# Attention phase: the row-maximum transpose (NM) moves to the next turn, with its DMA block, and the last probability-times-value group and its copy-out move along the unit order

A Trainium2 kernel in raw Bass, reviewed for correctness before it was run.

## The reference

~~~python
import numpy as np
import jax
import jax.numpy as jnp
def _softmax(x, axis=-1):
    return jax.nn.softmax(x, axis=axis)
def _gelu(x):
    return jax.nn.gelu(x, approximate=True)
def _silu(x):
    return jax.nn.silu(x)
def _sigmoid(x):
    return jax.nn.sigmoid(x)
def _layernorm(x, axis=-1, eps=1e-05):
    m = jnp.mean(x, axis=axis, keepdims=True)
    v = jnp.var(x, axis=axis, keepdims=True)
    return (x - m) / jnp.sqrt(v + eps)
def _scatter_add(tgt, idx, src, axis=0):
    return tgt.at[idx].add(src)
def _segment_sum(src, seg, n):
    return jax.ops.segment_sum(src, seg, n)
kernel_name = 'mk_macaron_d1_jaxref_r8_9ff5e4'
def setup_inputs(seed: int=0):
    np.random.seed(seed)
    _w = jnp.asarray
    def _L0_attn_setup():
        import jax, jax.numpy as jnp
        import numpy as np
        import math
        D_MODEL = 128
        N_HEADS = 16
        HEAD_DIM = D_MODEL // N_HEADS
        LAMBDA_INIT = 0.8 - 0.6 * math.exp(-0.3 * 0)
        EPS = 1e-06
        def _rope_cache(seq_len, head_dim, dtype):
            half = head_dim // 2
            inv_freq = 1.0 / 10000.0 ** (jnp.arange(half, dtype=jnp.float32) / max(half, 1))
            ang = jnp.arange(seq_len, dtype=jnp.float32)[:, None] * inv_freq[None, :]
            return (jnp.cos(ang).astype(dtype)[None, None], jnp.sin(ang).astype(dtype)[None, None])
        def _apply_rope(x, cos, sin):
            half = x.shape[-1] // 2
            x1, x2 = (x[..., :half], x[..., half:])
            return jnp.concatenate([x1 * cos - x2 * sin, x1 * sin + x2 * cos], axis=-1)
        key = jax.random.key(seed)
        ks = jax.random.split(key, 16)
        B, S, D = (2, 256, D_MODEL)
        s = 0.02
        return {'x': jax.random.normal(ks[0], (B, S, D), jnp.float32), 'Wq': jax.random.normal(ks[1], (2 * D, D), jnp.float32) * s, 'bq': jnp.zeros((2 * D,), jnp.float32), 'Wk': jax.random.normal(ks[2], (2 * D, D), jnp.float32) * s, 'bk': jnp.zeros((2 * D,), jnp.float32), 'Wv': jax.random.normal(ks[3], (D, D), jnp.float32) * s, 'bv': jnp.zeros((D,), jnp.float32), 'Wo': jax.random.normal(ks[4], (D, D), jnp.float32) * s, 'bo': jnp.zeros((D,), jnp.float32), 'head_norm_w': jnp.ones((N_HEADS, HEAD_DIM), jnp.float32), 'lq1': jax.random.normal(ks[5], (N_HEADS, HEAD_DIM), jnp.float32) * 0.1, 'lk1': jax.random.normal(ks[6], (N_HEADS, HEAD_DIM), jnp.float32) * 0.1, 'lq2': jax.random.normal(ks[7], (N_HEADS, HEAD_DIM), jnp.float32) * 0.1, 'lk2': jax.random.normal(ks[8], (N_HEADS, HEAD_DIM), jnp.float32) * 0.1}
    _L0_attn_in = _L0_attn_setup()
    def _L0_ffn_setup():
        import jax, jax.numpy as jnp
        import numpy as np
        DIM = 128
        NUM_EXPERTS = 8
        ACTIVE_EXPERTS = 2
        EXPERT_DIM = 256
        key = jax.random.key(seed)
        k1, k2, k3, k4 = jax.random.split(key, 4)
        x = jax.random.normal(k1, (1, 256, DIM), dtype=jnp.float32)
        gate_w = jax.random.normal(k2, (NUM_EXPERTS, DIM), dtype=jnp.float32) * 0.02
        balance_bias = jnp.zeros((NUM_EXPERTS,), dtype=jnp.float32)
        w1 = jax.random.normal(k3, (NUM_EXPERTS, EXPERT_DIM, DIM), dtype=jnp.float32) * 0.02
        w2 = jax.random.normal(k4, (NUM_EXPERTS, DIM, EXPERT_DIM), dtype=jnp.float32) * 0.02
        return {'x': x, 'gate_w': gate_w, 'balance_bias': balance_bias, 'w1': w1, 'w2': w2}
    _L0_ffn_in = _L0_ffn_setup()
    _d = {'L0_attn_x': _L0_attn_in['x'], 'L0_attn_Wq': _L0_attn_in['Wq'], 'L0_attn_bq': _L0_attn_in['bq'], 'L0_attn_Wk': _L0_attn_in['Wk'], 'L0_attn_bk': _L0_attn_in['bk'], 'L0_attn_Wv': _L0_attn_in['Wv'], 'L0_attn_bv': _L0_attn_in['bv'], 'L0_attn_Wo': _L0_attn_in['Wo'], 'L0_attn_bo': _L0_attn_in['bo'], 'L0_attn_head_norm_w': _L0_attn_in['head_norm_w'], 'L0_attn_lq1': _L0_attn_in['lq1'], 'L0_attn_lk1': _L0_attn_in['lk1'], 'L0_attn_lq2': _L0_attn_in['lq2'], 'L0_attn_lk2': _L0_attn_in['lk2'], 'L0_ffn_gate_w': _L0_ffn_in['gate_w'], 'L0_ffn_balance_bias': _L0_ffn_in['balance_bias'], 'L0_ffn_w1': _L0_ffn_in['w1'], 'L0_ffn_w2': _L0_ffn_in['w2']}
    _x0 = _d['L0_attn_x']
    _d['L0_attn_x'] = jax.random.normal(jax.random.fold_in(jax.random.key(seed), 1), (32, 256, 128), dtype=_x0.dtype)
    del _x0
    return _d
def reference(L0_attn_x, L0_attn_Wq, L0_attn_bq, L0_attn_Wk, L0_attn_bk, L0_attn_Wv, L0_attn_bv, L0_attn_Wo, L0_attn_bo, L0_attn_head_norm_w, L0_attn_lq1, L0_attn_lk1, L0_attn_lq2, L0_attn_lk2, L0_ffn_gate_w, L0_ffn_balance_bias, L0_ffn_w1, L0_ffn_w2):
    def _L0_attn_ref(x, Wq, bq, Wk, bk, Wv, bv, Wo, bo, head_norm_w, lq1, lk1, lq2, lk2):
        import jax, jax.numpy as jnp
        import numpy as np
        import math
        D_MODEL = 128
        N_HEADS = 16
        HEAD_DIM = D_MODEL // N_HEADS
        LAMBDA_INIT = 0.8 - 0.6 * math.exp(-0.3 * 0)
        EPS = 1e-06
        def _rope_cache(seq_len, head_dim, dtype):
            half = head_dim // 2
            inv_freq = 1.0 / 10000.0 ** (jnp.arange(half, dtype=jnp.float32) / max(half, 1))
            ang = jnp.arange(seq_len, dtype=jnp.float32)[:, None] * inv_freq[None, :]
            return (jnp.cos(ang).astype(dtype)[None, None], jnp.sin(ang).astype(dtype)[None, None])
        def _apply_rope(x, cos, sin):
            half = x.shape[-1] // 2
            x1, x2 = (x[..., :half], x[..., half:])
            return jnp.concatenate([x1 * cos - x2 * sin, x1 * sin + x2 * cos], axis=-1)
        B, S, D = x.shape
        H, hd = (N_HEADS, HEAD_DIM)
        dtype = x.dtype
        q = (x @ Wq.T + bq).reshape(B, S, H, 2 * hd).transpose(0, 2, 1, 3)
        k = (x @ Wk.T + bk).reshape(B, S, H, 2 * hd).transpose(0, 2, 1, 3)
        v = (x @ Wv.T + bv).reshape(B, S, H, hd).transpose(0, 2, 1, 3)
        q1, q2 = (q[..., :hd], q[..., hd:])
        k1, k2 = (k[..., :hd], k[..., hd:])
        cos, sin = _rope_cache(S, hd, dtype)
        q1, q2 = (_apply_rope(q1, cos, sin), _apply_rope(q2, cos, sin))
        k1, k2 = (_apply_rope(k1, cos, sin), _apply_rope(k2, cos, sin))
        scale = 1.0 / math.sqrt(hd)
        s1 = jnp.einsum('bhqd,bhkd->bhqk', q1, k1) * scale
        s2 = jnp.einsum('bhqd,bhkd->bhqk', q2, k2) * scale
        causal = jnp.triu(jnp.ones((S, S), bool), k=1)
        neg = jnp.finfo(dtype).min
        s1 = jnp.where(causal, neg, s1)
        s2 = jnp.where(causal, neg, s2)
        a1 = jax.nn.softmax(s1, axis=-1)
        a2 = jax.nn.softmax(s2, axis=-1)
        lam = LAMBDA_INIT + jnp.exp(jnp.sum(lq1 * lk1, -1)) - jnp.exp(jnp.sum(lq2 * lk2, -1))
        attn = a1 - lam.astype(dtype)[None, :, None, None] * a2
        out = jnp.einsum('bhqk,bhkd->bhqd', attn, v)
        rms = jnp.mean(out * out, axis=-1, keepdims=True)
        out = out * jax.lax.rsqrt(rms + EPS)
        out = out * head_norm_w[None, :, None, :]
        out = out * (1.0 - LAMBDA_INIT)
        out = out.transpose(0, 2, 1, 3).reshape(B, S, D)
        return out @ Wo.T + bo
    def _L0_ffn_ref(x, gate_w, balance_bias, w1, w2):
        import jax, jax.numpy as jnp
        import numpy as np
        DIM = 128
        NUM_EXPERTS = 8
        ACTIVE_EXPERTS = 2
        EXPERT_DIM = 256
        B, S, D = x.shape
        T = B * S
        xf = x.reshape(T, D)
        gate_logits = jnp.einsum('td,ed->te', xf, gate_w)
        gate_scores = jax.nn.sigmoid(gate_logits + balance_bias)
        topk_scores, topk_idx = jax.lax.top_k(gate_scores, ACTIVE_EXPERTS)
        topk_scores = topk_scores / (topk_scores.sum(axis=-1, keepdims=True) + 1e-06)
        comb = jnp.zeros((T, NUM_EXPERTS), dtype=x.dtype)
        comb = comb.at[jnp.arange(T)[:, None], topk_idx].add(topk_scores)
        h = jax.nn.silu(jnp.einsum('td,ehd->teh', xf, w1))
        expert_out = jnp.einsum('teh,edh->ted', h, w2)
        out = jnp.einsum('te,ted->td', comb, expert_out)
        return out.reshape(B, S, D)
    x = L0_attn_x
    x = x + 0.5 * _L0_ffn_ref(_layernorm(x, axis=-1), L0_ffn_gate_w, L0_ffn_balance_bias, L0_ffn_w1, L0_ffn_w2)
    x = x + _L0_attn_ref(_layernorm(x, axis=-1), L0_attn_Wq, L0_attn_bq, L0_attn_Wk, L0_attn_bk, L0_attn_Wv, L0_attn_bv, L0_attn_Wo, L0_attn_bo, L0_attn_head_norm_w, L0_attn_lq1, L0_attn_lk1, L0_attn_lq2, L0_attn_lk2)
    x = x + 0.5 * _L0_ffn_ref(_layernorm(x, axis=-1), L0_ffn_gate_w, L0_ffn_balance_bias, L0_ffn_w1, L0_ffn_w2)
    return x
_drawn_inputs = setup_inputs
def setup_inputs(seed=0):
    import zlib
    import numpy as np
    out = dict(_drawn_inputs(seed))
    spreads = {'L0_attn_bq': (0.0, 0.8),
     'L0_attn_bk': (0.0, 0.8),
     'L0_attn_bv': (0.0, 0.1),
     'L0_attn_bo': (0.0, 0.1),
     'L0_attn_head_norm_w': (1.0, 0.2),
     'L0_ffn_balance_bias': (0.0, 2.0)}
    factors = {'L0_attn_Wq': 8.0,
     'L0_attn_Wk': 8.0,
     'L0_attn_lq1': 8.0,
     'L0_attn_lk1': 8.0,
     'L0_attn_lq2': 8.0,
     'L0_attn_lk2': 8.0,
     'L0_ffn_gate_w': 25.721}
    for name, (base, spread) in spreads.items():
        noise = np.random.default_rng([zlib.crc32(name.encode()), seed]).standard_normal(out[name].shape)
        drawn = base * np.exp(spread * noise) if base else spread * noise
        out[name] = jnp.asarray(drawn.astype(out[name].dtype))
    for name, factor in factors.items():
        out[name] = (out[name] * factor).astype(out[name].dtype)
    return out
~~~

## The kernel before

This version passed the check below.

Parts that the change does not touch are left out, as marked.

~~~python
import math
from contextlib import ExitStack
import numpy as np
import concourse.bass as bass
from concourse import mybir
F32 = mybir.dt.float32
F32R = mybir.dt.float32r
BF16 = mybir.dt.bfloat16
U32 = mybir.dt.uint32
ALU = mybir.AluOpType
ACT = mybir.ActivationFunctionType
AX = mybir.AxisListType
P = 128
D = 128
B, S = 32, 256
T = B * S
H, HD = 16, 8
HS = 2 * H
LAMBDA_INIT = 0.8 - 0.6 * math.exp(-0.3 * 0)
RMS_EPS = 1e-6
LN_EPS = 1e-5
SCALE = 1.0 / math.sqrt(HD)
E, EH = 8, 256
MASKED = -1e30
# ... lines 25 to 31 left out
FT = 512
FB = T // FT
FTT = FT // P
HC = E * EH // P
HE = EH // P
NX = 3
NH = 4
NUP = 2
SCALE_LAG, LOW_LAG, DOWN_LAG = 1, 2, 3
POOL_LOW = (3, 4, 5, 6, 7)
PRODUCTS = ((0, 0), (0, 1), (1, 0))
LOW_ROW = 32
# ... lines 44 to 68 left out
def ffn(nc, tag, x_in, x_out, w):
    with ExitStack() as ctx:
        def sb(name, shape, dt=F32):
            return ctx.enter_context(nc.sbuf_tensor(f"{tag}_{name}", shape, dt))
        def ps(name, shape, dt=F32):
            return ctx.enter_context(nc.psum_tensor(f"{tag}_{name}", shape, dt))
        def sem(name):
            return ctx.enter_context(nc.semaphore(f"{tag}_{name}"))
# ... lines 77 to 152 left out
        LN, GATE = 3, 13
        ON_DVE = E - len(POOL_LOW)
# ... lines 155 to 467 left out
                    ahead = b.shift(1)
                    for e in range(E):
                        if b.c == 0 and e == 0:
                            pe.wait_ge(split_low, 3)
                        if e == 2 and ahead.exists():
                            if b.c == -1:
                                pe.wait_ge(split_low, 1)
                            gate_logits(ahead)
                        spread_weight(*b.behind(e, SCALE_LAG))
                        up_product(b, e)
                        if e == 0 and ahead.exists():
                            transpose_x(ahead)
                        if e == 0 and b.exists():
                            transpose_comb(b)
                        down_product(*b.behind(e, DOWN_LAG))
                        if e == 3 and b.shift(-1).exists():
                            transpose_y(b.shift(-1))
                blocks(pe, body)
NSLOT = 3
NP = 12
TERMS = ((0, 0), (0, 1), (0, 2), (1, 0), (1, 1), (2, 0))
ROWS = len(TERMS) * HD
AUG = 52
QB = S // P
NC4 = 4
VW = 32
ORDER = [("XT", 0), ("S", 0), ("T", 6), ("QK", 0), ("S", 1), ("T", 7), ("QK", 1), ("S", 2), ("T", 8), ("S", 3), ("T", 9),
         ("S", 4), ("T", 10), ("S", 5), ("T", 11), ("S", 6), ("T", 0), ("V", 0), ("S", 7), ("NT", 0), ("T", 1),
         ("S", 8), ("NT", 1), ("T", 2), ("OT", 0), ("S", 9), ("T", 3), ("OP", 0), ("S", 10), ("T", 4), ("S", 11), ("T", 5),
         ("NM", 0)]
UNITS = {"XT": 1, "QK": 2, "V": 1, "S": 12, "T": 12, "NT": 2, "OT": 1, "OP": 1, "NM": 1}
def offset(kind, u):
    if kind == "T":
        return -1 if u < 6 else -2
    return {"XT": 1, "QK": 1, "V": 1, "S": 0, "NM": 0, "NT": -2, "OT": -3, "OP": -3}[kind]
class Turn:
    def __init__(self, r, c, looped):
        self.r, self.c, self.looped = r, c, looped
    def runs(self, off):
        return self.looped or 0 <= self.c + off < B
    def at(self, off, per=1, add=0):
        return self.r * (3 * per) + ((self.c + off) * per + add)
    def slot(self, off):
        return (self.c + off) % NSLOT
    def uses(self, off, per=1):
        return self.r * per + ((self.c + off) // NSLOT + 1) * per
def turns(engine, body, first):
    start = 4
    for i in range(first, start):
        body(Turn(0, i, False))
    n = (B - 2 - start) // NSLOT
    with engine.Fori(0, n) as r:
        for k in range(NSLOT):
            body(Turn(r, start + k, True))
    for i in range(start + NSLOT * n, B + 3):
        body(Turn(0, i, False))
def attention(nc, tag, x_in, x_out, w):
    stack_q = nc.dram_tensor(f"{tag}_stack_q", (NSLOT, 2, AUG, H, S), BF16).ap()
    stack_k = nc.dram_tensor(f"{tag}_stack_k", (NSLOT, 2, AUG, H, S), BF16).ap()
    max_rows = nc.dram_tensor(f"{tag}_max_rows", (NSLOT, 2 * 3 * H, S), BF16).ap()
    with ExitStack() as ctx:
        def sb(name, shape, dt=F32):
            return ctx.enter_context(nc.sbuf_tensor(f"{tag}_{name}", shape, dt))
        def ps(name, shape, dt=F32):
            return ctx.enter_context(nc.psum_tensor(f"{tag}_{name}", shape, dt))
        def sem(name):
            return ctx.enter_context(nc.semaphore(f"{tag}_{name}"))
# ... lines 535 to 566 left out
        parts = sb("parts", [P, 2, 3, 2 * S], BF16)
        qs = sb("qs", [2 * AUG, NSLOT, H, S], BF16)
        kd = sb("kd", [2 * AUG, NSLOT, H, 2, S], BF16)
        v = sb("v", [P, NSLOT, QB, H, VW])
        nmax = sb("nmax", [P, QB, HS])
        nmax_left = sb("nmax_left", [P, QB, HS])
        nmax_parts = sb("nmax_parts", [P, QB, 2, 3, H], BF16)
        nmax_t = sb("nmax_t", [2 * 3 * H, S], BF16)
        prob = sb("prob", [P, NP, 1024])
        o_t = sb("o_t", [P, 4, 2, S])
# ... lines 577 to 605 left out
        stack_in = [sem(f"stack_in{k}") for k in range(NSLOT)]
        max_out = sem("max_out")
        max_in = sem("max_in")
        ln_step = sem("ln_step")
        rstd_ready = sem("rstd_ready")
        xn_ready = sem("xn_ready")
        pe = {kind: sem(f"{kind}_computed") for kind in UNITS}
        read = {kind: sem(f"{kind}_read") for kind in UNITS}
        qk_ready = sem("qk_ready")
        hi_ready = sem("hi_ready")
        left_step = sem("left_step")
        mid_ready = sem("mid_ready")
        max_step = sem("max_step")
        masked = sem("masked")
        prob_ready = sem("prob_ready")
# ... lines 621 to 625 left out
        NORM = 11
        def wait_unit(engine, turn, kind, n):
            wait(engine, pe[kind], turn.at(offset(kind, n), UNITS[kind], n + 1))
        with nc.Block() as block:
            @block.sync
            def _(sp):
                def load_x(turn):
                    wait_apart(sp, xn_ready, turn.at(2 - NSLOT, 1, 1))
                    sp.dma_start(x[:, turn.slot(2)], x_in[bass.ds(turn.at(2, S), S), :]
                                 .rearrange("(t p) d -> p t d", p=P)).then_inc(x_in_s[turn.slot(2)], 16)
                load_x(Turn(0, -2, False))
                for name, dst in (("wqk", wqk), ("bqk", bqk), ("wv", wv), ("wo", wo), ("rope", rope)):
                    sp.dma_start(dst[:], w[name]).then_inc(weights_in, 16)
                for name, dst in (("bv", bv), ("bo", bo), ("norm_w", norm_w)):
                    sp.dma_start(dst[:], w[name].partition_broadcast(P)).then_inc(weights_in, 16)
                for n, name in enumerate(("lq1", "lk1", "lq2", "lk2")):
                    sp.dma_start(lam_in[:, n], w[name].partition_broadcast(P)).then_inc(weights_in, 16)
                sp.wait_ge(dve_setup, 2)
                for k in range(NSLOT):
                    for s in range(2):
                        sp.dma_start(stack_k[k, s, ROWS:ROWS + 3].rearrange("r h q -> r (h q)")
                                     .rearrange("r (p n) -> p r n", p=16), one_rows[:]).then_inc(rows_in, 16)
                        sp.dma_start(stack_k[k, s, ROWS + 3:AUG].rearrange("r h q -> r (h q)")
                                     .rearrange("r (p n) -> p r n", p=16), zero_rows[:, 0:1]).then_inc(rows_in, 16)
                        sp.dma_start(stack_q[k, s, ROWS:AUG].rearrange("r h q -> r (h q)")
                                     .rearrange("r (p n) -> p r n", p=16), zero_rows[:]).then_inc(rows_in, 16)
                def body(turn):
                    if turn.runs(2) and not (turn.c == -2 and not turn.looped):
                        load_x(turn)
                    if turn.runs(-3):
                        wait_apart(sp, read["OP"], turn.at(-4, 1, 1))
                        sp.dma_start(xr[:, turn.slot(-3)], x_in[bass.ds(turn.at(-3, S), S), :]
                                     .rearrange("(t p) d -> p t d", p=P)).then_inc(xr_in[turn.slot(-3)], 16)
                    if turn.runs(1):
                        k = turn.slot(1)
                        for n, dst in ((0, stack_q), (1, stack_k)):
                            wait_apart(sp, left_step, turn.at(1, 4, 3 + n))
                            for term, part in enumerate(t[n] for t in TERMS):
                                rows = dst[k, :, term * HD:(term + 1) * HD].rearrange("s d (pp c) q -> s (d pp) (c q)", c=2)
                                sp.dma_start(rows, parts[:, n, part]).then_inc(stack_out, 16)
                        wait_apart(sp, stack_out, turn.at(1, 16 * 2 * len(TERMS), 16 * 2 * len(TERMS)))
                        sp.wait_ge(rows_in, 16 * 6 * NSLOT)
                        wait_apart(sp, pe["T"], turn.at(1 - NSLOT, 12, 12))
                        sp.dma_start(qs[:, k], stack_q[k].rearrange("s r h q -> (s r) h q")).then_inc(stack_in[k], 16)
                        for s in range(2):
                            sp.dma_start(kd[s * AUG:(s + 1) * AUG, k, :, s, :], stack_k[k, s]).then_inc(stack_in[k], 16)
                    if turn.runs(-3):
                        wait_apart(sp, read["OP"], turn.at(-3, 1, 1))
                        wait_apart(sp, stored, turn.at(-3, 16))
                        sp.dma_start(x_out[bass.ds(turn.at(-3, S), S), :].rearrange("(t p) d -> p t d", p=P),
                                     xo[:, turn.slot(-3)]).then_inc(stored, 16)
                    if turn.runs(0):
                        k = turn.slot(0)
                        wait_apart(sp, read["NM"], turn.at(0, 1, 1))
                        sp.dma_start(max_rows[k], nmax_t[:]).then_inc(max_out, 16)
                        wait_apart(sp, max_out, turn.at(0, 16, 16))
                        for s in range(2):
                            sp.dma_start(qs[s * AUG + ROWS:s * AUG + ROWS + 3, k], max_rows[k, 3 * H * s:3 * H * (s + 1)]
                                         .rearrange("(r h) q -> r h q", r=3)).then_inc(max_in, 16)
                turns(sp, body, -1)
                sp.wait_ge(stored, 16 * B)
            @block.gpsimd
            def _(pool):
                nc.gpsimd.memset(ident[:], 0.0)
                nc.gpsimd.memset(mask[:], 0.0)
                nc.gpsimd.memset(minus_half[:], -0.5).then_inc(setup, 1)
                pool.wait_ge(setup, 1)
                nc.gpsimd.affine_select(out=ident[:], in_=ident[:], compare_op=ALU.not_equal, fill=1.0,
                                        base=0, pattern=[[-1, P]], channel_multiplier=1)
                nc.gpsimd.affine_select(out=mask[:], in_=mask[:], compare_op=ALU.is_ge, fill=MASKED,
                                        base=0, pattern=[[0, 2], [-1, P]], channel_multiplier=1).then_inc(setup, 1)
                def ln_rstd(turn):
                    wait(pool, ln_step, turn.at(2, 3, 3))
                    nc.gpsimd.tensor_tensor(rstd[:], var_eps[:], minus_half[:], ALU.pow).then_inc(rstd_ready, 1)
                def low_part(turn, n, what):
                    if not turn.runs(1):
                        return
                    if what == "sum":
                        wait(pool, read["QK"], turn.at(1, 2, n + 1))
                        wait(pool, left_step, turn.at(0, 4, n + 1))
                        nc.gpsimd.tensor_tensor(qk[:, n], turned[:, n, 0], turned[:, n, 1], ALU.add).then_inc(qk_ready, 1)
                    elif what == "less high":
                        wait(pool, hi_ready, turn.at(1, 2, n + 1))
                        nc.gpsimd.tensor_tensor(left[:, n], qk[:, n], parts[:, n, 0], ALU.subtract).then_inc(left_step, 1)
                    else:
# ... lines 711 to 728 left out
                def scaled(turn):
# ... lines 730 to 732 left out
                    wait(pool, pool_norm, turn.at(-3, 5, 3))
                    wait(pool, pe["OT"], turn.at(-4, 1, 1))
                    nc.gpsimd.tensor_tensor(o_f[:], o_n[:].rearrange("p b h d -> p b (h d)"),
                                            norm_w[:].unsqueeze(1).to_broadcast([P, QB, D]), ALU.mult).then_inc(pool_norm, 1)
                    wait(pool, xr_in[turn.slot(-3)], turn.uses(-3, 16))
                    wait(pool, read["OP"], turn.at(-4, 1, 1))
                    nc.gpsimd.tensor_tensor(xrb[:], xr[:, turn.slot(-3)], bo[:].unsqueeze(1).to_broadcast([P, QB, D]),
                                            ALU.add).then_inc(pool_norm, 1)
                pool.wait_ge(dve_setup, 6)
                pool.wait_ge(weights_in, 16 * 12)
                def body(turn):
                    for kind, u in ORDER:
                        if kind == "T" and turn.runs(offset(kind, u)):
                            causal(turn, u)
                        if kind == "T" and u >= 6:
                            low_part(turn, u % 2, ("sum", "less high", "low")[u // 2 - 3])
                        if (kind, u) == ("T", 0) and turn.runs(-3):
                            scaled(turn)
                        if (kind, u) == ("T", 4) and turn.runs(-2):
                            streams(turn)
                        if (kind, u) == ("S", 8) and turn.runs(2):
                            ln_rstd(turn)
                ln_rstd(Turn(0, -2, False))
                turns(pool, body, -1)
            @block.scalar
            def _(act):
                act.wait_ge(dve_setup, 3)
                nc.scalar.activation(ln_ms[:], y0[:], ACT.Ln).then_inc(lam_ready, 1)
                act.wait_ge(lam_sums, 1)
                nc.scalar.activation(lam_exp[:], lam_sum[:], ACT.Exp).then_inc(lam_ready, 1)
                def body(turn):
                    for kind, u in ORDER:
                        if kind == "XT" and turn.runs(1):
                            wait_unit(act, turn, kind, u)
                            wait(act, pe["V"], turn.at(0, 1, 1))
                            nc.scalar.activation(xt[:], ring[:, 0, 0:S], ACT.Copy).then_inc(read["XT"], 1)
                        if kind == "T" and turn.runs(offset(kind, u)):
                            wait_unit(act, turn, kind, u)
                            wait(act, pv_done, turn.at(offset(kind, u), 4, (u - NP) // 3 + 1))
                            nc.scalar.activation(prob[:, u % NP], ring[:, ORDER.index((kind, u)) % 3], ACT.Exp,
                                                 scale=SCALE).then_inc(prob_ready, 1)
                        if (kind, u) in (("T", 7), ("T", 8)) and turn.runs(1):
                            n = u - 7
                            wait(act, qk_ready, turn.at(1, 2, n + 1))
                            wait(act, stack_out, turn.at(0, 16 * 2 * len(TERMS), 16 * 2 * len(TERMS)))
                            nc.scalar.activation(parts[:, n, 0], qk[:, n], ACT.Copy).then_inc(hi_ready, 1)
                        if (kind, u) in (("T", 9), ("T", 10)) and turn.runs(1):
                            n = u - 9
                            wait(act, left_step, turn.at(1, 4, n + 1))
                            nc.scalar.activation(parts[:, n, 1], left[:, n], ACT.Copy).then_inc(mid_ready, 1)
                        if (kind, u) == ("T", 5) and turn.runs(-1):
                            o_copy(turn, -1, 0)
                        if (kind, u) in (("T", 8), ("T", 11), ("T", 0)) and turn.runs(-2):
                            o_copy(turn, -2, {8: 1, 11: 2, 0: 3}[u])
                        if (kind, u) == ("T", 6) and turn.runs(-3):
                            wait(act, norm_step, turn.at(-3, NORM, 7))
                            nc.scalar.activation(ln_ms[:], ms_eps[:], ACT.Ln).then_inc(rms_step, 1)
                            wait(act, rms_step, turn.at(-3, 2, 1))
                            nc.scalar.activation(y0[:], ln_ms[:], ACT.Exp, scale=-0.5).then_inc(rms_step, 1)
                        if kind == "OT" and turn.runs(-3):
                            wait_unit(act, turn, kind, u)
                            wait(act, pe["OP"], turn.at(-4, 1, 1))
                            nc.scalar.activation(of_t[:], ring[:, ORDER.index((kind, u)) % 3, 0:S],
                                                 ACT.Copy).then_inc(read["OT"], 1)
                        if kind == "NM" and turn.runs(0):
                            wait_unit(act, turn, kind, u)
                            wait(act, max_out, turn.at(-1, 16, 16))
                            nc.scalar.activation(nmax_t[:], ring[0:2 * 3 * H, ORDER.index((kind, u)) % 3, 0:S // 2]
                                                 .bitcast(BF16), ACT.Copy).then_inc(read["NM"], 1)
                def o_copy(turn, off, g):
                    wait(act, pv_done, turn.at(off, 4, g + 1))
                    wait(act, pe["NT"], turn.at(off - 1, 2, 2))
                    nc.scalar.activation(o_t[:, g], o_ps[:, g % 2], ACT.Copy).then_inc(o_copied, 1)
                turns(act, body, -1)
            @block.vector
            def _(dve):
                nc.vector.memset(one_rows[:], 1.0).then_inc(dve_setup, 1)
                nc.vector.memset(zero_rows[:], 0.0).then_inc(dve_setup, 1)
                nc.vector.memset(y0[:], 1.0).then_inc(dve_setup, 1)
                nc.vector.memset(v[:], 0.0).then_inc(dve_setup, 1)
                nc.vector.memset(kd[:].bitcast(U32), 0).then_inc(dve_setup, 1)
                dve.wait_ge(dve_setup, 4)
                nc.vector.memset(v[:, :, :, :, HD:HD + 1], 1.0).then_inc(dve_setup, 1)
                dve.wait_ge(setup, 2)
                nc.vector.tensor_copy(ident16[:], ident[:]).then_inc(dve_setup, 1)
                dve.wait_ge(weights_in, 16 * 12)
                for n in range(2):
                    last = nc.vector.tensor_tensor(lam_prod[:, n], lam_in[:, 2 * n], lam_in[:, 2 * n + 1], ALU.mult)
                last.then_inc(lam_step, 1)
                dve.wait_ge(lam_step, 1)
                nc.vector.tensor_reduce(lam_sum[:], lam_prod[:].rearrange("p n (h d) -> p n h d", d=HD), AX.X,
                                        ALU.add).then_inc(lam_sums, 1)
                nc.vector.memset(stream_w[:, :, 0], 1.0)
# ... lines 826 to 841 left out
                def normalise(turn):
                    wait(dve, rstd_ready, turn.at(2, 1, 1))
                    wait(dve, pe["XT"], turn.at(1, 1, 1))
                    for t in range(QB):
                        last = nc.vector.tensor_scalar(xn[:, t], x[:, turn.slot(2), t], mean_var[:, t, 0:1],
                                                       rstd[:, t:t + 1], ALU.subtract, ALU.mult)
                    last.then_inc(xn_ready, 1)
                def body(turn):
                    def norm(instruction, off, n):
                        instruction.then_inc(norm_step, 1)
                        wait(dve, norm_step, turn.at(off, NORM, n))
                    for pos, (kind, u) in enumerate(ORDER):
                        if not turn.runs(offset(kind, u)):
                            pass
                        elif kind == "QK":
                            wait_unit(dve, turn, kind, u)
                            wait(dve, qk_ready, turn.at(0, 2, u + 1))
                            for partner in range(2):
                                for c in range(2):
                                    col = (2 * partner + c) * S
                                    n = 4 * u + 2 * partner + c
                                    last = nc.vector.scalar_tensor_tensor(
                                        out=turned[:, u, partner, c * S:(c + 1) * S], in0=ring[:, pos % 3, col:col + S],
                                        scalar=bqk[:, n:n + 1], in1=rope[:, partner], op0=ALU.add, op1=ALU.mult)
                            last.then_inc(read["QK"], 1)
                        elif kind == "V":
                            wait_unit(dve, turn, kind, u)
                            wait(dve, pv_done, turn.at(1 - NSLOT, 4, 4))
                            for t in range(QB):
                                last = nc.vector.tensor_tensor(
                                    v[:, turn.slot(1), t, :, 0:HD],
                                    ring[:, pos % 3, t * D:(t + 1) * D].rearrange("p (h d) -> p h d", d=HD),
                                    bv[:].rearrange("p (h d) -> p h d", d=HD), ALU.add)
                            last.then_inc(read["V"], 1)
                        elif kind == "S":
                            wait_unit(dve, turn, kind, u)
                            if u == 0:
                                wait(dve, max_step, turn.at(-1, 4, 4))
                            b, n, width = (0, 8 * u, P) if u < 4 else (1, 4 * (u - 4), S)
                            cnt = 1024 // width
                            nc.vector.tensor_reduce(nmax[:, b, n:n + cnt], ring[:, pos % 3]
                                                    .rearrange("p (a k) -> p a k", k=width), AX.X, ALU.max,
                                                    negate=True).then_inc(read["S"], 1)
                        elif kind == "NT":
                            wait_unit(dve, turn, kind, u)
                            got = ring[:, pos % 3].rearrange("p (a c) -> p a c", c=VW)
# ... lines 888 to 891 left out
                            nc.vector.tensor_tensor(o_w[:, u], got[:, :, 0:HD],
                                                    rsum_w[:, u].unsqueeze(2).to_broadcast([P, HS, HD]),
                                                    ALU.mult).then_inc(norm_step, 1)
                        elif kind == "OP":
                            wait_unit(dve, turn, kind, u)
                            wait(dve, pool_norm, turn.at(-3, 5, 5))
                            wait(dve, stored, turn.at(-4, 16, 16))
                            nc.vector.tensor_tensor(xo[:, turn.slot(-3)], ring[:, pos % 3, 0:S]
                                                    .rearrange("p (t d) -> p t d", d=D), xrb[:], ALU.add).then_inc(read["OP"], 1)
                        if (kind, u) == ("XT", 0) and turn.runs(-3):
                            wait(dve, pool_norm, turn.at(-3, 5, 2))
                            nc.vector.tensor_reduce(ms[:], o_sq[:].rearrange("p b h d -> p (b h) d"), AX.X,
                                                    ALU.add).then_inc(ms_ready, 1)
                            wait(dve, ms_ready, turn.at(-3, 1, 1))
                            nc.vector.tensor_scalar(ms_eps[:], ms[:], 1.0 / HD, RMS_EPS, ALU.mult,
                                                    ALU.add).then_inc(norm_step, 1)
                        if (kind, u) == ("S", 1) and turn.runs(-3):
                            wait(dve, rms_step, turn.at(-3, 2, 2))
                            norm(nc.vector.tensor_tensor(newton[:], ms_eps[:], y0[:], ALU.mult), -3, 8)
                            norm(nc.vector.tensor_tensor(newton2[:], newton[:], y0[:], ALU.mult), -3, 9)
                            norm(nc.vector.tensor_scalar(newton[:], newton2[:], -0.5, 1.5, ALU.mult, ALU.add), -3, 10)
                            nc.vector.tensor_tensor(rrms[:], newton[:], y0[:], ALU.mult).then_inc(norm_step, 1)
                        if (kind, u) == ("S", 7) and turn.runs(2):
                            ln_stats(turn)
                        if (kind, u) == ("S", 10) and turn.runs(2):
                            normalise(turn)
                        if (kind, u) == ("S", 11) and turn.runs(0):
                            def part(instruction, n):
                                instruction.then_inc(max_step, 1)
                                wait(dve, max_step, turn.at(0, 4, n))
                            def rows(n):
                                return nmax_parts[:, :, :, n].rearrange("p b s h -> p b h s")
                            def flat(t):
                                return t[:].rearrange("p b (h s) -> p b h s", s=2)
                            wait(dve, read["S"], turn.at(0, 12, 12))
                            wait(dve, pe["NM"], turn.at(-1, 1, 1))
                            part(nc.vector.tensor_copy(rows(0), flat(nmax)), 1)
                            part(nc.vector.tensor_tensor(flat(nmax_left), flat(nmax), rows(0), ALU.subtract), 2)
                            part(nc.vector.tensor_copy(rows(1), flat(nmax_left)), 3)
                            nc.vector.tensor_tensor(rows(2), flat(nmax_left), rows(1), ALU.subtract).then_inc(max_step, 1)
                first = Turn(0, -2, False)
                ln_stats(first)
# ... lines 934 to 936 left out
            def _(te):
                te.wait_ge(dve_setup, 7)
                te.wait_ge(weights_in, 16 * 12)
                def free(turn, pos):
                    back = pos - 3
                    c = turn.c
                    while True:
                        if back < 0:
                            back, c = back + len(ORDER), c - 1
                        if not turn.looped and c < -1:
                            return
                        kind, u = ORDER[back]
                        before = Turn(turn.r, c, turn.looped)
                        if before.runs(offset(kind, u)):
                            break
                        back -= 3
                    if kind == "T":
                        wait(te, prob_ready, before.at(offset(kind, u), 12, u + 1))
                    elif kind == "NT":
                        wait(te, norm_step, before.at(offset(kind, u), NORM, 3 * u + 3))
                    else:
                        wait(te, read[kind], before.at(offset(kind, u), UNITS[kind], u + 1))
                def mm(out, lhs, rhs, start=True, stop=True):
                    return nc.tensor.matmul(out, lhs, rhs, start=start, stop=stop)
                def weigh(turn, off, g):
                    wait(te, masked, turn.at(off, 12, 3 * g + 3))
                    wait(te, o_copied, turn.at(off, 4, g - 1))
                    k = turn.slot(off)
                    for j in range(2):
# ... lines 966 to 973 left out
                def body(turn):
                    for pos, (kind, u) in enumerate(ORDER):
                        buf = ring[:, pos % 3]
                        if turn.runs(offset(kind, u)):
                            free(turn, pos)
                            if kind == "XT":
                                wait(te, xn_ready, turn.at(1, 1, 1))
                                for t in range(QB):
                                    last = nc.tensor.transpose(buf[:, t * P:(t + 1) * P], xn[:, t], ident[:])
                            elif kind == "QK":
                                wait(te, read["XT"], turn.at(1, 1, 1))
                                for n in range(4):
                                    last = mm(buf[:, n * S:(n + 1) * S], wqk[:, 4 * u + n], xt[:])
# ... lines 987 to 989 left out
                            elif kind == "S":
                                k = turn.slot(0)
                                if u == 0:
                                    wait(te, stack_in[k], turn.uses(0, 48))
                                b, h0, width = (0, 4 * u, P) if u < 4 else (1, 2 * (u - 4), S)
                                for n in range(1024 // (2 * width)):
                                    out = buf[:, n * 2 * width:(n + 1) * 2 * width].rearrange("q (s k) -> q s k", s=2)
                                    mm(out, qs[:, k, h0 + n, b * P:(b + 1) * P], kd[:, k, h0 + n, :, 0:width], stop=False)
                                    last = mm(out[:, :, b * P:(b + 1) * P], ident16[:], mask[:], start=False)
                            elif kind == "T":
                                k = turn.slot(offset(kind, u))
                                if u == 0:
                                    wait(te, max_in, turn.at(-1, 32, 32))
                                g, n = divmod(u, 3)
                                for i in range(8 if n == 2 else 4):
                                    hs = 8 * g + (i if n == 2 else 4 * n + i)
                                    b = 1 if n == 2 else 0
                                    q0 = b * P
                                    last = mm(buf[:, i * (S - q0):(i + 1) * (S - q0)],
                                              kd[:, k, hs // 2, hs % 2, b * P:(b + 1) * P], qs[:, k, hs // 2, q0:S])
                            elif kind == "NT":
                                wait(te, o_copied, turn.at(-2, 4, 4))
                                for n in range(8):
                                    last = nc.tensor.transpose(buf[:, n * P:(n + 1) * P],
                                                               o_t[:, n // 2, n % 2, u * P:(u + 1) * P], ident[:])
                            elif kind == "OT":
                                wait(te, pool_norm, turn.at(-3, 5, 4))
                                for t in range(QB):
                                    last = nc.tensor.transpose(buf[:, t * P:(t + 1) * P], o_f[:, t], ident[:])
                            elif kind == "OP":
                                wait(te, read["OT"], turn.at(-3, 1, 1))
                                for t in range(QB):
                                    last = mm(buf[:, t * D:(t + 1) * D], of_t[:, t * P:(t + 1) * P], wo[:])
                            elif kind == "NM":
                                wait(te, max_step, turn.at(0, 4, 4))
                                for b in range(QB):
                                    last = nc.tensor.transpose(
                                        buf[0:2 * 3 * H, b * P // 2:(b + 1) * P // 2].bitcast(BF16),
                                        nmax_parts[:, b].rearrange("p s r h -> p (s r h)"), ident16[:])
                            last.then_inc(pe[kind], 1)
                        if (kind, u) == ("T", 4) and turn.runs(-1):
                            weigh(turn, -1, 0)
                        if (kind, u) in (("T", 7), ("T", 10), ("S", 6)) and turn.runs(-2):
                            weigh(turn, -2, {7: 1, 10: 2, 6: 3}[u])
                turns(te, body, -1)
def layout(L0_attn_x, L0_attn_Wq, L0_attn_bq, L0_attn_Wk, L0_attn_bk, L0_attn_Wv, L0_attn_bv, L0_attn_Wo, L0_attn_bo,
           L0_attn_head_norm_w, L0_attn_lq1, L0_attn_lk1, L0_attn_lq2, L0_attn_lk2, L0_ffn_gate_w,
           L0_ffn_balance_bias, L0_ffn_w1, L0_ffn_w2):
    c = np.ascontiguousarray
    order = np.array([[[[(2 * pp + ch) * 2 * HD + s * HD + d for pp in range(H // 2)] for d in range(HD)]
                       for s in range(2)] for ch in range(2)]).reshape(2, P)
    partner = np.where(order % HD < HD // 2, order + HD // 2, order - HD // 2)
    rows = np.stack([order, partner])
    wqk = np.stack([L0_attn_Wq[rows], L0_attn_Wk[rows]])
    bqk = np.stack([L0_attn_bq[rows], L0_attn_bk[rows]])
    half = HD // 2
    freq = np.float32(1.0) / np.power(np.float32(10000.0), np.arange(half, dtype=np.float32) / np.float32(half))
    angle = (np.arange(S, dtype=np.float32)[None, :] * freq[:, None]).astype(np.float64)
    d = order[0] % HD
    cos = np.cos(angle)[d % half]
    sin = np.sin(angle)[d % half] * np.where(d < half, -1.0, 1.0)[:, None]
    return {
        "x": c(L0_attn_x.reshape(T, D)),
        "gate_w": c(L0_ffn_gate_w.T),
        "gate_b": c(L0_ffn_balance_bias),
        "w1": c(L0_ffn_w1.reshape(E * EH, D).T),
        "w2": c(L0_ffn_w2.transpose(0, 2, 1).reshape(HC, P, D).transpose(1, 0, 2).reshape(P, HC * D)),
        "wqk": c(wqk.reshape(2 * NC4, P, D).transpose(2, 0, 1)),
        "bqk": c(bqk.reshape(2 * NC4, P).T),
        "wv": c(L0_attn_Wv.T),
# ... lines 1060 to 1067 left out
def build(nc, a, out):
    x1 = nc.dram_tensor("x1", (T, D), F32).ap()
    x2 = nc.dram_tensor("x2", (T, D), F32).ap()
# ... lines 1071 to 1073 left out
def kernel(**inputs):
# ... lines 1075 to 1079 left out
    aps = {n: nc.dram_tensor(n, a.shape, mybir.dt.from_np(a.dtype), kind="ExternalInput").ap()
           for n, a in arrays.items()}
    out = nc.dram_tensor("out", (T, D), F32, kind="ExternalOutput").ap()
# ... lines 1083 to 1086 left out
~~~

## The change

The transpose of the negated row maxima stood at the end of a turn, where the tensor engine had to wait for the vector engine to finish splitting the maxima. It now runs early in the following turn, after the first QK unit, so that the split and the DMA round trip overlap other work. Offsets, semaphore targets and the sync engine's block are shifted by one batch to match. The last `weigh` group and its `o_copy` each move to a later unit, so that the tensor and scalar engines meet them when their inputs are ready.

~~~diff
--- before.py
+++ after.py
@@ -490,17 +490,16 @@
 AUG = 52
 QB = S // P
 NC4 = 4
 VW = 32
-ORDER = [("XT", 0), ("S", 0), ("T", 6), ("QK", 0), ("S", 1), ("T", 7), ("QK", 1), ("S", 2), ("T", 8), ("S", 3), ("T", 9),
+ORDER = [("XT", 0), ("S", 0), ("T", 6), ("QK", 0), ("NM", 0), ("S", 1), ("T", 7), ("QK", 1), ("S", 2), ("T", 8), ("S", 3), ("T", 9),
          ("S", 4), ("T", 10), ("S", 5), ("T", 11), ("S", 6), ("T", 0), ("V", 0), ("S", 7), ("NT", 0), ("T", 1),
-         ("S", 8), ("NT", 1), ("T", 2), ("OT", 0), ("S", 9), ("T", 3), ("OP", 0), ("S", 10), ("T", 4), ("S", 11), ("T", 5),
-         ("NM", 0)]
+         ("S", 8), ("NT", 1), ("T", 2), ("OT", 0), ("S", 9), ("T", 3), ("OP", 0), ("S", 10), ("T", 4), ("S", 11), ("T", 5)]
 UNITS = {"XT": 1, "QK": 2, "V": 1, "S": 12, "T": 12, "NT": 2, "OT": 1, "OP": 1, "NM": 1}
 def offset(kind, u):
     if kind == "T":
         return -1 if u < 6 else -2
-    return {"XT": 1, "QK": 1, "V": 1, "S": 0, "NM": 0, "NT": -2, "OT": -3, "OP": -3}[kind]
+    return {"XT": 1, "QK": 1, "V": 1, "S": 0, "NM": -1, "NT": -2, "OT": -3, "OP": -3}[kind]
 class Turn:
     def __init__(self, r, c, looped):
         self.r, self.c, self.looped = r, c, looped
     def runs(self, off):
@@ -655,8 +654,16 @@
                     if turn.runs(-3):
                         wait_apart(sp, read["OP"], turn.at(-4, 1, 1))
                         sp.dma_start(xr[:, turn.slot(-3)], x_in[bass.ds(turn.at(-3, S), S), :]
                                      .rearrange("(t p) d -> p t d", p=P)).then_inc(xr_in[turn.slot(-3)], 16)
+                    if turn.runs(-1):
+                        k = turn.slot(-1)
+                        wait_apart(sp, read["NM"], turn.at(-1, 1, 1))
+                        sp.dma_start(max_rows[k], nmax_t[:]).then_inc(max_out, 16)
+                        wait_apart(sp, max_out, turn.at(-1, 16, 16))
+                        for s in range(2):
+                            sp.dma_start(qs[s * AUG + ROWS:s * AUG + ROWS + 3, k], max_rows[k, 3 * H * s:3 * H * (s + 1)]
+                                         .rearrange("(r h) q -> r h q", r=3)).then_inc(max_in, 16)
                     if turn.runs(1):
                         k = turn.slot(1)
                         for n, dst in ((0, stack_q), (1, stack_k)):
                             wait_apart(sp, left_step, turn.at(1, 4, 3 + n))
@@ -673,16 +680,8 @@
                         wait_apart(sp, read["OP"], turn.at(-3, 1, 1))
                         wait_apart(sp, stored, turn.at(-3, 16))
                         sp.dma_start(x_out[bass.ds(turn.at(-3, S), S), :].rearrange("(t p) d -> p t d", p=P),
                                      xo[:, turn.slot(-3)]).then_inc(stored, 16)
-                    if turn.runs(0):
-                        k = turn.slot(0)
-                        wait_apart(sp, read["NM"], turn.at(0, 1, 1))
-                        sp.dma_start(max_rows[k], nmax_t[:]).then_inc(max_out, 16)
-                        wait_apart(sp, max_out, turn.at(0, 16, 16))
-                        for s in range(2):
-                            sp.dma_start(qs[s * AUG + ROWS:s * AUG + ROWS + 3, k], max_rows[k, 3 * H * s:3 * H * (s + 1)]
-                                         .rearrange("(r h) q -> r h q", r=3)).then_inc(max_in, 16)
                 turns(sp, body, -1)
                 sp.wait_ge(stored, 16 * B)
             @block.gpsimd
             def _(pool):
@@ -781,10 +780,10 @@
                             wait(act, left_step, turn.at(1, 4, n + 1))
                             nc.scalar.activation(parts[:, n, 1], left[:, n], ACT.Copy).then_inc(mid_ready, 1)
                         if (kind, u) == ("T", 5) and turn.runs(-1):
                             o_copy(turn, -1, 0)
-                        if (kind, u) in (("T", 8), ("T", 11), ("T", 0)) and turn.runs(-2):
-                            o_copy(turn, -2, {8: 1, 11: 2, 0: 3}[u])
+                        if (kind, u) in (("T", 8), ("T", 11), ("T", 1)) and turn.runs(-2):
+                            o_copy(turn, -2, {8: 1, 11: 2, 1: 3}[u])
                         if (kind, u) == ("T", 6) and turn.runs(-3):
                             wait(act, norm_step, turn.at(-3, NORM, 7))
                             nc.scalar.activation(ln_ms[:], ms_eps[:], ACT.Ln).then_inc(rms_step, 1)
                             wait(act, rms_step, turn.at(-3, 2, 1))
@@ -793,11 +792,11 @@
                             wait_unit(act, turn, kind, u)
                             wait(act, pe["OP"], turn.at(-4, 1, 1))
                             nc.scalar.activation(of_t[:], ring[:, ORDER.index((kind, u)) % 3, 0:S],
                                                  ACT.Copy).then_inc(read["OT"], 1)
-                        if kind == "NM" and turn.runs(0):
+                        if kind == "NM" and turn.runs(-1):
                             wait_unit(act, turn, kind, u)
-                            wait(act, max_out, turn.at(-1, 16, 16))
+                            wait(act, max_out, turn.at(-2, 16, 16))
                             nc.scalar.activation(nmax_t[:], ring[0:2 * 3 * H, ORDER.index((kind, u)) % 3, 0:S // 2]
                                                  .bitcast(BF16), ACT.Copy).then_inc(read["NM"], 1)
                 def o_copy(turn, off, g):
                     wait(act, pv_done, turn.at(off, 4, g + 1))
@@ -1020,18 +1019,18 @@
                                 wait(te, read["OT"], turn.at(-3, 1, 1))
                                 for t in range(QB):
                                     last = mm(buf[:, t * D:(t + 1) * D], of_t[:, t * P:(t + 1) * P], wo[:])
                             elif kind == "NM":
-                                wait(te, max_step, turn.at(0, 4, 4))
+                                wait(te, max_step, turn.at(-1, 4, 4))
                                 for b in range(QB):
                                     last = nc.tensor.transpose(
                                         buf[0:2 * 3 * H, b * P // 2:(b + 1) * P // 2].bitcast(BF16),
                                         nmax_parts[:, b].rearrange("p s r h -> p (s r h)"), ident16[:])
                             last.then_inc(pe[kind], 1)
                         if (kind, u) == ("T", 4) and turn.runs(-1):
                             weigh(turn, -1, 0)
-                        if (kind, u) in (("T", 7), ("T", 10), ("S", 6)) and turn.runs(-2):
-                            weigh(turn, -2, {7: 1, 10: 2, 6: 3}[u])
+                        if (kind, u) in (("T", 7), ("T", 10), ("T", 0)) and turn.runs(-2):
+                            weigh(turn, -2, {7: 1, 10: 2, 0: 3}[u])
                 turns(te, body, -1)
 def layout(L0_attn_x, L0_attn_Wq, L0_attn_bq, L0_attn_Wk, L0_attn_bk, L0_attn_Wv, L0_attn_bv, L0_attn_Wo, L0_attn_bo,
            L0_attn_head_norm_w, L0_attn_lq1, L0_attn_lk1, L0_attn_lq2, L0_attn_lk2, L0_ffn_gate_w,
            L0_ffn_balance_bias, L0_ffn_w1, L0_ffn_w2):
~~~

## The check

The check is the build for the chip, then a run in the instruction-level simulator with its race detector on. The run must end, and the outputs must be finite and agree with the reference within bounds. The ways it can end:

A. it passes
B. a data race: two accesses to the same memory (SBUF, PSUM or DRAM) that nothing orders, a PSUM bank conflict among them
C. a semaphore race: a wait that different increments can meet, or an increment or clear that is not ordered with a wait and can change what the wait sees
D. deadlock or hang: instructions wait on each other for ever, whether the build finds the cycle, the simulator stops, or the run times out
E. NaN or inf turns up in an output or on the way
F. wrong values: finite, but they differ from the reference by more than the check allows
G. a read of memory that was never written or still holds another tile's data, or an access out of bounds
H. the build refuses the kernel: no space, an operand or instruction that the hardware rules do not allow, or a check of the builder such as low-precision accumulation
I. the chip stops the program with an error

## The review, before the run

**Ring positions.** `ORDER` still has 33 entries, so `pos % 3` still closes over a turn. NM is now at position 4 and everything from S1 to T5 moves up by one. Readers use `ORDER.index(...) % 3` or `pos % 3`, and the literal `ring[:, 0, 0:S]` belongs to XT, still at position 0. `free` walks back in threes over the new list and takes NM's batch from `offset`. Safe.

**NM chain, turn t, batch t-1.**
- PE waits `max_step` at 4(t-1)+4, which DVE reaches after S11 of turn t-1.
- DVE rewrites `nmax_parts` at S11 of turn t only after `pe["NM"]` reaches t, which happens at position 4 of that turn.
- ACT waits `max_out` at `turn.at(-2, 16, 16)` before overwriting `nmax_t`, so the previous DMA has read it.

All three hold.

**SP block.** It waits `read["NM"]` for t-1, writes `max_rows`, waits `max_out`, then writes three rows per half of `qs` slot (t-1)%3. S of that batch has ended by then, through `read["S"]`, `max_step` and NM. T0 of that batch waits `max_in` at 32t, which is two DMAs of 16 per batch. The stack DMA of the same turn targets slot (t+1)%3, a different one. The block now precedes the stack block, and nothing earlier in SP's turn depends on T0. Batches 0 to 31 are covered by turns 1 to 32. Safe.

**`max_in` and `max_out` increments.** Batch t's DMAs follow NM of turn t+1. PE reaches that only after T0 of turn t has waited for batch t-1's 32. No two batches mix.

**`prob` reuse.** T0 waits `pv_done` 4(t-1)-3, group 0 of batch t-2, done in turn t-1. T3 needs group 1, done after T7. T9 needs group 3 of the previous batch, now after T0 of turn t-1. All are satisfied.

**`o_ps`, `o_t` and `o_copied`: the least trusted place.** `weigh(turn, -2, 3)` now follows T0 (position 17) on PE. It needs masked T11 and two copies, and both exist by then. ACT's matching `o_copy(turn, -2, 3)` now hangs on `("T", 1)`. In ACT's body the T branch comes first, so the order there is:

1. `wait_unit(act, turn, kind, u)` for T1, meaning `pe["T"]` >= 12(t-1)+2.
2. The Exp of T1.
3. `o_copy` group 3, which increments `o_copied` to 4(t-2)+4.

PE's order after T0 is weigh 3, V0 (18), S7 (19), NT0 (20), T1 (21). NT0 does `wait(te, o_copied, turn.at(-2, 4, 4))`, which is 4(t-2)+4. That value includes the fourth copy.

Numbers for turn 2, the first turn where NT runs:
- ACT has copied groups 0 (T5 of turn 1), 1 (T8) and 2 (T11), so `o_copied` = 3.
- PE stands at NT0 and needs 4.
- ACT stands at T1 and needs `pe["T"]` >= 14. PE has issued 12 units of batch 0 and T0 of batch 1, so the count is 13.
- T1 comes after NT0 in PE's program order, so neither side can advance.

In the old version `o_copy` 3 sat at T0 (position 16), ahead of NT0 (position 19), so there was no cycle. The only visible increment of `o_copied` is in `o_copy`, and the name appears in no other role. The engines run their streams in order: the Trainium skill, "TensorE: Matmul & The Clock Gate", says only weight loads are pulled ahead while matmuls stay in program order, and it makes ScalarE strict FIFO. Nothing breaks the cycle. The other engines then stall behind it: DVE on NT0, Pool on `prob_ready` for T1.

**Earlier failures.** Turns -1 to 1 show no new unordered access. NM first runs in turn 1 with its whole chain in place. Shapes, dtypes and the bf16 transpose into PSUM are unchanged. Numerics do not change.

Chances: A 3%, B 2%, C 1%, D 91%, E 0.5%, F 1%, G 0.5%, H 1%, I 0%.

Forecast: D

## The result

The version deadlocked.

~~~text
DeadlockException: Deadlock detected!
simulate(): machine quiescent with 46 timeline(s) still parked — deadlock:
  core 0 I-4461: parked on SemWait { wait: SyncWait { sync_type: semaphore, id: 175, ant_name: Some("att_NM_read"), wait_mode: sem_ge_imm, wait_value: Some(3), wait_reg: None }, receive_overhead_ns: 0 }
  core 0 I-5010: parked on SemWait { wait: SyncWait { sync_type: semaphore, id: 182, ant_name: Some("att_prob_ready"), wait_mode: sem_ge_imm, wait_value: Some(14), wait_reg: None }, receive_overhead_ns: 8 }
  core 0 I-5861: parked on SemWait { wait: SyncWait { sync_type: semaphore, id: 162, ant_name: Some("att_T_computed"), wait_mode: sem_ge_imm, wait_value: Some(14), wait_reg: None }, receive_overhead_ns: 4 }
  core 0 I-6950: parked on SemWait { wait: SyncWait { sync_type: semaphore, id: 163, ant_name: Some("att_NT_computed"), wait_mode: sem_ge_imm, wait_value: Some(1), wait_reg: None }, receive_overhead_ns: 7 }
  core 0 I-6952: parked on DeviceAcquire { device: Engine { engine: DVE, component: WAIT_STAGE }, role: OTHER, parts: DeviceParts { mask: 65535, mode: 0 } }
  core 0 I-6954: parked on DeviceAcquire { device: Engine { engine: DVE, component: WAIT_STAGE }, role: OTHER, parts: DeviceParts { mask: 65535, mode: 0 } }
  core 0 I-6956: parked on DeviceAcquire { device: Engine { engine: DVE, component: WAIT_STAGE }, role: OTHER, parts: DeviceParts { mask: 65535, mode: 0 } }
  core 0 I-6958: parked on DeviceAcquire { device: Engine { engine: DVE, component: WAIT_STAGE }, role: OTHER, parts: DeviceParts { mask: 65535, mode: 0 } }
  core 0 I-6960: parked on DeviceAcquire { device: Engine { engine: DVE, component: WAIT_STAGE }, role: OTHER, parts: DeviceParts { mask: 65535, mode: 0 } }
  core 0 I-6962: parked on DeviceAcquire { device: Engine { engine: DVE, component: WAIT_STAGE }, role: OTHER, parts: DeviceParts { mask: 65535, mode: 0 } }
  core 0 I-6964: parked on DeviceAcquire { device: Engine { engine: DVE, component: WAIT_STAGE }, role: OTHER, parts: DeviceParts { mask: 65535, mode: 0 } }
  core 0 I-6966: parked on DeviceAcquire { device: Engine { engine: DVE, component: WAIT_STAGE }, role: OTHER, parts: DeviceParts { mask: 65535, mode: 0 } }
  core 0 I-8455: parked on DeviceAcquire { device: Engine { engine: PE, component: WAIT_STAGE }, role: OTHER, parts: DeviceParts { mask: 65535, mode: 0 } }
  core 0 I-8455: parked on SemWait { wait: SyncWait { sync_type: semaphore, id: 184, ant_name: Some("att_o_copied"), wait_mode: sem_ge_imm, wait_value: Some(4), wait_reg: None }, receive_overhead_ns: 29 }
[cut]
~~~

## The repair

A later version passed the same check. Against the failing version:

~~~diff
--- before.py
+++ after.py
@@ -775,20 +775,20 @@
                             wait(act, qk_ready, turn.at(1, 2, n + 1))
                             wait(act, stack_out, turn.at(0, 16 * 2 * len(TERMS), 16 * 2 * len(TERMS)))
                             nc.scalar.activation(parts[:, n, 0], qk[:, n], ACT.Copy).then_inc(hi_ready, 1)
                         if (kind, u) in (("T", 9), ("T", 10)) and turn.runs(1):
                             n = u - 9
                             wait(act, left_step, turn.at(1, 4, n + 1))
                             nc.scalar.activation(parts[:, n, 1], left[:, n], ACT.Copy).then_inc(mid_ready, 1)
                         if (kind, u) == ("T", 5) and turn.runs(-1):
                             o_copy(turn, -1, 0)
-                        if (kind, u) in (("T", 8), ("T", 11), ("T", 1)) and turn.runs(-2):
-                            o_copy(turn, -2, {8: 1, 11: 2, 1: 3}[u])
+                        if (kind, u) in (("T", 8), ("T", 11), ("T", 0)) and turn.runs(-2):
+                            o_copy(turn, -2, {8: 1, 11: 2, 0: 3}[u])
                         if (kind, u) == ("T", 6) and turn.runs(-3):
                             wait(act, norm_step, turn.at(-3, NORM, 7))
                             nc.scalar.activation(ln_ms[:], ms_eps[:], ACT.Ln).then_inc(rms_step, 1)
                             wait(act, rms_step, turn.at(-3, 2, 1))
                             nc.scalar.activation(y0[:], ln_ms[:], ACT.Exp, scale=-0.5).then_inc(rms_step, 1)
                         if kind == "OT" and turn.runs(-3):
                             wait_unit(act, turn, kind, u)
                             wait(act, pe["OP"], turn.at(-4, 1, 1))
                             nc.scalar.activation(of_t[:], ring[:, ORDER.index((kind, u)) % 3, 0:S],
~~~

## Why

**The fault.** In ACT's body the fourth copy of `o_ps` now hangs on T1: `if (kind, u) in (("T", 8), ("T", 11), ("T", 1)) and turn.runs(-2):` with the map `{8: 1, 11: 2, 1: 3}`. In the passing version it hung on T0. The consumer on PE, NT0, stands between T0 and T1 in `ORDER`, and it was left there.

**Code order on the two engines.** The changed `ORDER` gives T0 position 17, V0 18, S7 19, NT0 20 and T1 21.

- PE issues T0, `weigh(turn, -2, 3)`, V0, S7, NT0, T1. Before its transposes NT0 executes `wait(te, o_copied, turn.at(-2, 4, 4))`.
- ACT, at T1, first executes `wait_unit(act, turn, kind, u)`, then the Exp. Only after that does it reach `o_copy` for group 3, whose copy ends in `.then_inc(o_copied, 1)`.

So PE at NT0 waits for ACT's fourth copy, which stands behind ACT's wait for T1. ACT waits for PE's T1, which stands behind NT0.

**The arithmetic.** NT has offset -2, so turn 2 is the first turn in which it runs, for batch 0.

- PE needs `o_copied` at 4·0 + 4 = 4. ACT has made three copies: group 0 at T5 of turn 1, groups 1 and 2 at T8 and T11 of turn 2.
- ACT needs `pe["T"]` at 12·1 + 2 = 14. PE has finished the twelve T units of batch 0 and T0 of batch 1, which is 13.

**The tool message.** The two halves of the cycle are printed: `att_o_copied` with value 4, and `att_T_computed` with value 14. The printed code has only one wait that gives 14 there, ACT's T1. The value 4 fits NT0 of turn 2: `weigh` for group 1 in turn 3 would also ask for 4, but PE cannot have got that far, because DVE is still parked on `att_NT_computed` 1.

The other waits follow from the cycle:

- DVE waits for the first NT, 2·0 + 1 = 1, with later DVE instructions queued behind it.
- `att_prob_ready` 14 is the Exp of batch 1's T1, which ACT has not issued. It fits Pool's masking step, whose lines are left out.
- SP waits for `att_NM_read` 3, which is NM of turn 3. That is further along than PE can get.

**The repair.** It puts group 3's copy back on `("T", 0)`, with the map `{8: 1, 11: 2, 0: 3}`. In turn 2 ACT then needs `pe["T"]` 13 and the `pv_done` of group 3 for it, besides waits on work that stands earlier in PE's stream. On PE that group's `weigh` directly follows T0 and precedes NT0. It waits for T11 to be masked and for two earlier copies, neither of which needs the fourth copy. The fourth copy is therefore issued before ACT asks for T1, and NT0 can run. This cures the fault: the cycle is gone, and no wait was dropped or weakened.

**What has nothing to do with it.** The repair changes only these two lines. NM's new position and offset, SP's moved block, the shifted NM waits and PE's `weigh` for group 3 after T0 all stay in the version that passed. Putting `weigh` back after S6 would not have helped by itself (not run), since NT0 would still precede T1.

**What is not settled.** The message is cut and names no engine on its semaphore waits. A second line for I-8455 ties the `att_o_copied` wait to PE; the other engines are assigned from the code. A second placement, with NT0 after T1 on PE, was not run.

## On a chip

It would hang on a chip too: the code's waits form a closed cycle, and the Trainium skill's "TensorE: Matmul & The Clock Gate" says that matmuls keep program order and that ScalarE's queue is strict FIFO, so neither engine can pass its wait. "Debugging Trainium Hangs" lists unsatisfiable semaphore waits as a cause of kernel hangs. No chip run is shown.

## The review in hindsight

The review named both the cause and the letter. The step that decided it was writing out PE's units after T0 ("weigh 3, V0 (18), S7 (19), NT0 (20), T1 (21)") beside ACT's order inside the T1 step, where the wait and the Exp come before `o_copy`. It then put numbers to the first turn with NT: 3 copies against 4, and 13 T units against 14. The tool printed exactly 4 and 14, and DVE on the first NT and `att_prob_ready` 14 also came out as it said.

It also cleared the NM move, SP's reordered block and the `prob` reuse, and the passing repair keeps all of these unchanged.

One remark is loose: it says `o_copied` "appears in no other role", though `weigh` also waits on it at `turn.at(off, 4, g - 1)`. That wait needs only earlier copies there, and the review had counted them, so the conclusion does not suffer.

## What to carry to other kernels

When a step is moved to a later unit in a hand-scheduled, multi-engine order, find, on every other engine, the first wait that needs the step's increment. Where that engine also produces the step's new trigger, check that the trigger comes earlier than that wait in its stream. A step attached behind another unit's wait inherits that wait, so moving it by one unit can close a cycle. Count both semaphores for the first turn in which the consumer runs; here 3 against 4 and 13 against 14 showed the deadlock without a run.
